# A change to a kernel

A Trainium2 kernel in Tile for eight cores. Each change is traced through the code before it is run; then its result is given, and at the end why.

## The inputs

From the reference program:

~~~python
kernel_name = 'mk_adaln_d1_jaxref_r8_e5762d'
~~~

The reference program's inputs, by name, type and shape, before any split over the cores:

~~~text
L0_attn_x: bfloat16 [8, 512, 128]
L0_attn_W_in: bfloat16 [4, 128, 776]
L0_attn_conv_w: bfloat16 [4, 512, 4]
L0_attn_conv_b: bfloat16 [4, 512]
L0_attn_dt_bias: bfloat16 [4, 8]
L0_attn_A_log: bfloat16 [4, 8]
L0_attn_D: bfloat16 [4, 8]
L0_attn_gate_norm_w: bfloat16 [4, 256]
L0_attn_W_out: bfloat16 [4, 256, 128]
L0_attn_block_norm_w: bfloat16 [4, 128]
L0_attn_final_norm_w: bfloat16 [128]
L0_ffn_norm_weight: bfloat16 [128]
L0_ffn_router_w: bfloat16 [8, 128]
L0_ffn_sw1: bfloat16 [128, 512]
L0_ffn_sb1: bfloat16 [512]
L0_ffn_sw2: bfloat16 [512, 128]
L0_ffn_sb2: bfloat16 [128]
L0_ffn_ew1: bfloat16 [8, 128, 512]
L0_ffn_eb1: bfloat16 [8, 512]
L0_ffn_ew2: bfloat16 [8, 512, 128]
L0_ffn_eb2: bfloat16 [8, 128]
L0_c: bfloat16 [8, 128]
L0_wmod: bfloat16 [128, 768]
~~~

## The kernel

This version passes the check below. Lines that stand in the diff are not repeated here, as marked.

~~~python
from concourse import mybir
import concourse.bass as bass
ACT = mybir.ActivationFunctionType
ALU = mybir.AluOpType
F32 = mybir.dt.float32
BF = mybir.dt.bfloat16
# ... lines 7 to 12 stand in the diff
def kernel(tc, ins, outs):
# ... lines 14 to 20 stand in the diff
        tc.tile_pool(name="ps", bufs=1, space=bass.MemoryType.PSUM) as pp,
# ... lines 22 to 121 stand in the diff
        V.tensor_scalar(chalf[:], ccol[:], 0.5, None, ALU.mult)
        sil = cp.tile([128, 1], F32, name="sil")
        V.scalar_tensor_tensor(sil[:], cth[:], 1.0, chalf[:], ALU.add, ALU.mult)
        silp = [cp.tile([128, 128], BF, name=f"silp{i}") for i in range(3)]
        rem = sil
        for i in range(3):
            hb = cp.tile([128, 1], BF, name=f"silb{i}")
            V.tensor_copy(hb[:], rem[:])
            V.tensor_copy(silp[i][:], hb[:].to_broadcast([128, 128]))
            if i < 2:
                nr = cp.tile([128, 1], F32, name=f"silr{i}")
# ... lines 133 to 139 stand in the diff
            S.copy(mod[:].rearrange("p s d -> p (s d)")[:, a:b], mp[:, 0:b - a])
# ... lines 141 to 207 stand in the diff
        state = [None] * NL
# ... lines 209 to 218 stand in the diff
            o0 = c * CT
            S.copy(H[:, 3 + o0:3 + o0 + CT], tp[:])
# ... lines 221 to 347 stand in the diff
            sq = wp.tile([128, 2, 128], BF, name="sq" + nm, tag="sq")
# ... lines 349 to 377 stand in the diff
            hl = wp.tile([128, 2, 128], BF, name="hl" + nm, tag="hl")
            V.tensor_copy(hl[:, 0], nf[:])
            V.tensor_sub(hl[:, 1], nf[:], hl[:, 0])
# ... lines 381 to 392 stand in the diff
            m8 = wp.tile([128, 8], F32, name="m8" + nm, tag="m8")
            V.max(m8[:], pr[:])
            cm = wp.tile([128, 8], F32, name="cm" + nm, tag="cm")
            V.scalar_tensor_tensor(cm[:], pr[:], m8[:, 1:2], pr[:], ALU.is_ge, ALU.mult)
            sw = wp.tile([128, 1], F32, name="sw" + nm, tag="sw")
            V.reduce_sum(sw[:], cm[:], axis=mybir.AxisListType.X)
            V.tensor_scalar(sw[:], sw[:], 1e-6, None, ALU.add)
            V.reciprocal(sw[:], sw[:])
            cb_ = cp.tile([128, 8], F32, name="cb" + nm)
            V.tensor_scalar(cb_[:], cm[:], sw[:], None, ALU.mult)
            combs[c] = cb_
            cbb = wp.tile([128, 8], BF, name="cbb" + nm, tag="cbb")
# ... lines 405 to 420 stand in the diff
            if nxt < NL * NC and tick >= nxt * PERIOD:
                live.append(run(nxt))
                nxt += 1
            for g_ in list(live):
                try:
                    next(g_)
# ... lines 427 to 457 stand in the diff
                else:
                    V.scalar_tensor_tensor(accs[c][:], ep[:], combs[c][:, e:e + 1], accs[c][:], ALU.mult, ALU.add)
# ... lines 460 to 466 stand in the diff
            (recv,) = cc.sems
            cc.remote_dma_broadcast_einops(every[:], mine[:].rearrange("p c d -> p (c d)"), remote_sem=recv, repeat="R p f -> S p R f")
            cc.wait_inc(recv, 16, acquire=[every[:]])
        for r in range(8):
            nc.sync.dma_start(out=out[r].rearrange("(c p) d -> p c d", p=128), in_=every[:, r, :].rearrange("p (c d) -> p c d", d=128))
~~~

## The check

Each version is built for the chip and then run in the instruction-level simulator with its race detector on. The run must end, and the outputs must be finite and agree with the reference within bounds. A version can fail by a data race, a semaphore race, a deadlock, NaN or inf, wrong values, a read of memory that it has not written, or a refusal by the build. The simulator fills memory that was never written with NaN and refuses most reads of bytes that still belong to an earlier tile. Tile gives a tile its slot at its first write; tiles of one tag take their slots in the order in which the code first writes them, while other ready work may be reordered; a deadlock over slots is found when the kernel is built.

## Change 1, to the kernel above

~~~diff
--- before.py
+++ after.py
@@ -7,6 +7,7 @@
 NL = 4
 NC = 4
 CT = 128
+PERIOD = 4
 def input_shard_spec():
     sh = ("core_a", "core_b", "hbm")
     return {"L0_attn_x": (sh, None, None), "L0_c": (sh, None)}
@@ -14,7 +15,7 @@
     nc = tc.nc
     V, S, G, T = nc.vector, nc.scalar, nc.gpsimd, nc.tensor
     out = outs[0]
-    x_d = ins["L0_attn_x"]
+    I = {k[3:]: v[:] for k, v in ins.items()}
     with (
         tc.tile_pool(name="const", bufs=1) as cp,
         tc.tile_pool(name="work", bufs=4) as wp,
@@ -22,100 +23,89 @@
     ):
         def misc(shape, dt, name):
             return pp.tile(shape, dt, name=name, tag="misc", bufs=3)
+        ones = cp.tile([128, 512], BF, name="ones")
+        V.memset(ones[:], 1.0)
+        for i in range(14):
+            wps = pp.tile([128, 512], F32, name=f"warm{i}", tag="pA")
+            T.matmul(wps[:], lhsT=ones[:, 0:128], rhs=ones[:], start=True, stop=True)
         xin = cp.tile([128, NC, 128], BF, name="xin")
-        nc.sync.dma_start(out=xin[:], in_=x_d[0].rearrange("(c p) d -> p c d", p=128))
+        nc.sync.dma_start(out=xin[:], in_=I["attn_x"][0].rearrange("(c p) d -> p c d", p=128))
         ccol = cp.tile([128, 1], BF, name="ccol")
-        nc.scalar.dma_start(out=ccol[:], in_=ins["L0_c"][:].rearrange("o d -> d o"))
+        nc.sync.dma_start(out=ccol[:], in_=I["c"].rearrange("o d -> d o"))
         wmod = cp.tile([128, 768], BF, name="wmod")
-        nc.scalar.dma_start(out=wmod[:], in_=ins["L0_wmod"][:, :])
-        wi_raw, cwb = [], []
-        for l in range(NL):
-            t = cp.tile([128, 776], BF, name=f"wir{l}")
-            nc.sync.dma_start(out=t[:], in_=ins["L0_attn_W_in"][l])
-            wi_raw.append(t)
-            t2 = cp.tile([128, 512, 4], BF, name=f"cwb{l}")
-            nc.gpsimd.dma_start(
-                out=t2[:].rearrange("p c k -> p (c k)"),
-                in_=ins["L0_attn_conv_w"][l].rearrange("c k -> (c k)").partition_broadcast(128),
-            )
-            cwb.append(t2)
-        rows = cp.tile([64, 128], BF, name="rows")
-        V.memset(rows[:], 0.0)
-        nc.scalar.dma_start(out=rows[0:4, :], in_=ins["L0_attn_block_norm_w"][:, :])
-        nc.scalar.dma_start(out=rows[4:12, :], in_=ins["L0_attn_gate_norm_w"][:].rearrange("l (g p) -> (l g) p", p=128))
-        nc.scalar.dma_start(out=rows[12:16, :], in_=ins["L0_ffn_sb1"][:].rearrange("(g p) -> g p", p=128))
-        nc.scalar.dma_start(out=rows[16:48, :], in_=ins["L0_ffn_eb1"][:].rearrange("e (g p) -> (e g) p", p=128))
-        nc.scalar.dma_start(out=rows[48:56, :], in_=ins["L0_ffn_router_w"][:, :])
-        cbrow = cp.tile([1, NL, 512], BF, name="cbrow")
-        nc.scalar.dma_start(out=cbrow[:], in_=ins["L0_attn_conv_b"][:].unsqueeze(0))
-        dtbrow = cp.tile([1, NL, 8], BF, name="dtbrow")
-        nc.scalar.dma_start(out=dtbrow[:], in_=ins["L0_attn_dt_bias"][:].unsqueeze(0))
+        nc.sync.dma_start(out=wmod[:], in_=I["wmod"])
+        rows = cp.tile([12, 128], BF, name="rows")
+        nc.sync.dma_start(out=rows[0:4, :], in_=I["attn_block_norm_w"])
+        nc.sync.dma_start(out=rows[4:12, :], in_=I["attn_gate_norm_w"].rearrange("l (g p) -> (l g) p", p=128))
+        wi_raw = [cp.tile([128, 776], BF, name=f"wir{l}") for l in range(NL)]
+        cwb = [cp.tile([128, 512, 4], BF, name=f"cwb{l}") for l in range(NL)]
+        def load_w(l, eng):
+            eng.dma_start(out=wi_raw[l][:], in_=I["attn_W_in"][l])
+            eng.dma_start(out=cwb[l][:].rearrange("p c k -> p (c k)"), in_=I["attn_conv_w"][l].rearrange("c k -> (c k)").partition_broadcast(128))
+        load_w(0, nc.gpsimd)
+        cbz = cp.tile([128, NL, 512], BF, name="cbz")
+        G.memset(cbz[:, 0].bitcast(mybir.dt.uint32), 0)
+        V.memset(cbz[:, 1:4].bitcast(mybir.dt.uint32), 0)
+        nc.gpsimd.dma_start(out=cbz[0:1], in_=I["attn_conv_b"].unsqueeze(0))
+        dtbz = cp.tile([128, NL, 8], BF, name="dtbz")
+        V.memset(dtbz[:], 0.0)
+        nc.gpsimd.dma_start(out=dtbz[0:1], in_=I["attn_dt_bias"].unsqueeze(0))
         alb = cp.tile([128, NL, 8], BF, name="alb")
-        nc.scalar.dma_start(out=alb[:].rearrange("p l h -> p (l h)"), in_=ins["L0_attn_A_log"][:].rearrange("l h -> (l h)").partition_broadcast(128))
+        nc.gpsimd.dma_start(out=alb[:].rearrange("p l h -> p (l h)"), in_=I["attn_A_log"].rearrange("l h -> (l h)").partition_broadcast(128))
         Db = cp.tile([128, NL, 8], BF, name="Db")
-        nc.scalar.dma_start(out=Db[:].rearrange("p l h -> p (l h)"), in_=ins["L0_attn_D"][:].rearrange("l h -> (l h)").partition_broadcast(128))
-        fwb = cp.tile([128, 128], BF, name="fwb")
-        nc.scalar.dma_start(out=fwb[:], in_=ins["L0_attn_final_norm_w"][:].partition_broadcast(128))
-        nwb = cp.tile([128, 128], BF, name="nwb")
-        nc.scalar.dma_start(out=nwb[:], in_=ins["L0_ffn_norm_weight"][:].partition_broadcast(128))
+        nc.gpsimd.dma_start(out=Db[:].rearrange("p l h -> p (l h)"), in_=I["attn_D"].rearrange("l h -> (l h)").partition_broadcast(128))
         wo_raw = cp.tile([128, NL, 2, 128], BF, name="wo_raw")
         for l in range(NL):
-            nc.sync.dma_start(out=wo_raw[:, l], in_=ins["L0_attn_W_out"][l].rearrange("(g p) d -> p g d", p=128))
+            nc.sync.dma_start(out=wo_raw[:, l], in_=I["attn_W_out"][l].rearrange("(g p) d -> p g d", p=128))
+            if l > 0:
+                load_w(l, nc.sync)
+        fwb = cp.tile([128, 128], BF, name="fwb")
+        nc.sync.dma_start(out=fwb[:], in_=I["attn_final_norm_w"].partition_broadcast(128))
+        nwb = cp.tile([128, 128], BF, name="nwb")
+        nc.sync.dma_start(out=nwb[:], in_=I["ffn_norm_weight"].partition_broadcast(128))
+        rows2 = cp.tile([44, 128], BF, name="rows2")
+        nc.sync.dma_start(out=rows2[0:4, :], in_=I["ffn_sb1"].rearrange("(g p) -> g p", p=128))
+        nc.sync.dma_start(out=rows2[4:36, :], in_=I["ffn_eb1"].rearrange("e (g p) -> (e g) p", p=128))
+        nc.sync.dma_start(out=rows2[36:44, :], in_=I["ffn_router_w"])
         sw1 = cp.tile([128, 512], BF, name="sw1")
-        nc.sync.dma_start(out=sw1[:], in_=ins["L0_ffn_sw1"][:, :])
+        nc.sync.dma_start(out=sw1[:], in_=I["ffn_sw1"])
         sw2 = cp.tile([128, 4, 128], BF, name="sw2")
-        nc.sync.dma_start(out=sw2[:], in_=ins["L0_ffn_sw2"][:].rearrange("(g p) o -> p g o", p=128))
+        nc.sync.dma_start(out=sw2[:], in_=I["ffn_sw2"].rearrange("(g p) o -> p g o", p=128))
         ew1 = cp.tile([128, 8, 512], BF, name="ew1")
-        nc.sync.dma_start(out=ew1[:], in_=ins["L0_ffn_ew1"][:].rearrange("e d h -> d e h"))
+        nc.sync.dma_start(out=ew1[:], in_=I["ffn_ew1"].rearrange("e d h -> d e h"))
         ew2 = cp.tile([128, 8, 4, 128], BF, name="ew2")
-        for e in range(8):
-            nc.sync.dma_start(out=ew2[:, e], in_=ins["L0_ffn_ew2"][e].rearrange("(g p) o -> p g o", p=128))
-        sb2row = cp.tile([1, 128], BF, name="sb2row")
-        nc.scalar.dma_start(out=sb2row[:], in_=ins["L0_ffn_sb2"][:].unsqueeze(0))
-        eb2 = cp.tile([8, 128], BF, name="eb2")
-        nc.scalar.dma_start(out=eb2[:], in_=ins["L0_ffn_eb2"][:, :])
-        ones = cp.tile([128, 128], BF, name="ones")
-        V.memset(ones[:], 1.0)
+        nc.sync.dma_start(out=ew2[:].rearrange("p e g o -> p (e g) o"), in_=I["ffn_ew2"].rearrange("e (g p) o -> p (e g) o", p=128))
+        b2z = cp.tile([128, 2, 128], BF, name="b2z")
+        V.memset(b2z[:].bitcast(mybir.dt.uint32), 0)
+        nc.sync.dma_start(out=b2z[0:1, 0, :], in_=I["ffn_sb2"].unsqueeze(0))
+        nc.sync.dma_start(out=b2z[0:8, 1, :], in_=I["ffn_eb2"])
         mhalf = cp.tile([128, 4], F32, name="mhalf")
         V.memset(mhalf[:], -0.5)
         ident = cp.tile([128, 128], BF, name="ident")
-        G.affine_select(out=ident[:], in_=ones[:], pattern=[[1, 128]], compare_op=ALU.is_equal, fill=0.0, base=0, channel_multiplier=-1)
+        G.affine_select(out=ident[:], in_=ones[:, 0:128], pattern=[[1, 128]], compare_op=ALU.is_equal, fill=0.0, base=0, channel_multiplier=-1)
+        orow = cp.tile([128, 128], BF, name="orow")
+        V.memset(orow[:], 0.0)
+        V.memset(orow[0:1, :], 1.0)
         tri = cp.tile([128, 128], BF, name="tri")
-        G.affine_select(out=tri[:], in_=ones[:], pattern=[[1, 128]], compare_op=ALU.is_ge, fill=0.0, base=0, channel_multiplier=-1)
-        selhv = cp.tile([16, 8], F32, name="selhv")
-        onesf = cp.tile([128, 64], F32, name="onesf")
-        V.memset(onesf[:], 1.0)
-        s8a = cp.tile([16, 8], F32, name="s8a")
-        G.affine_select(out=s8a[:], in_=onesf[0:16, 0:8], pattern=[[1, 8]], compare_op=ALU.is_equal, fill=0.0, base=0, channel_multiplier=-1)
-        G.affine_select(out=selhv[:], in_=onesf[0:16, 0:8], pattern=[[1, 8]], compare_op=ALU.is_equal, fill=0.0, base=8, channel_multiplier=-1)
-        V.tensor_add(selhv[:], selhv[:], s8a[:])
-        sel = cp.tile([16, 8, 128], BF, name="sel")
-        V.tensor_copy(sel[:], selhv[:].unsqueeze(2).to_broadcast([16, 8, 128]))
-        lomask = cp.tile([16, 1], F32, name="lomask")
-        G.affine_select(out=lomask[:], in_=onesf[0:16, 0:1], pattern=[[0, 1]], compare_op=ALU.is_ge, fill=0.0, base=-8, channel_multiplier=1)
-        V.tensor_scalar(lomask[:], lomask[:], -1.0, None, ALU.mult)
-        NVM = 4
-        vml = []
-        for i in range(NVM):
-            t = cp.tile([128, 128], BF, name=f"vml{i}")
+        G.affine_select(out=tri[:], in_=ones[:, 0:128], pattern=[[1, 128]], compare_op=ALU.is_ge, fill=0.0, base=0, channel_multiplier=-1)
+        s8 = cp.tile([128, 2, 8], BF, name="s8")
+        for j in range(2):
+            G.affine_select(out=s8[:, j], in_=ones[:, 0:8], pattern=[[1, 8]], compare_op=ALU.is_equal, fill=0.0, base=32 * j, channel_multiplier=-1)
+        s8s = cp.tile([128, 8], F32, name="s8s")
+        V.tensor_add(s8s[:], s8[:, 0], s8[:, 1])
+        sel = cp.tile([128, 8, 128], BF, name="sel")
+        V.tensor_copy(sel[:], s8s[:].unsqueeze(2).to_broadcast([128, 8, 128]))
+        vml = [cp.tile([128, 128], BF, name=f"vml{i}") for i in range(4)]
+        for t in vml:
             V.memset(t[:], 0.0)
-            t3 = t[64:128, :].rearrange("p (b two) -> p b two", two=2)
-            G.affine_select(out=t3, in_=ones[64:128, :].rearrange("p (b two) -> p b two", two=2), pattern=[[1, 64], [0, 2]], compare_op=ALU.is_equal, fill=0.0, base=0, channel_multiplier=-1)
-            vml.append(t)
+        rep2 = ident[64:128, 64:128].unsqueeze(2).to_broadcast([64, 64, 2])
+        for t in vml:
+            V.tensor_copy(t[64:128, :].rearrange("p (b two) -> p b two", two=2), rep2)
+        mrow = cp.tile([128, 128], BF, name="mrow")
+        V.tensor_scalar(mrow[64:128, :].rearrange("p (b two) -> p b two", two=2), tri[64:128, 64:128].unsqueeze(2).to_broadcast([64, 64, 2]), -1.0, 30000.0, ALU.add, ALU.mult)
         vmr = cp.tile([128, 8, 128], BF, name="vmr")
-        V.memset(vmr[:], 0.0)
-        V.tensor_scalar(vmr[0:16], sel[:], -1.0, None, ALU.mult)
-        zer = cp.tile([128, 128], BF, name="zer")
-        V.memset(zer[:], 0.0)
-        mrow = cp.tile([128, 128], BF, name="mrow")
-        G.affine_select(out=mrow[64:128, :].rearrange("p (b two) -> p b two", two=2), in_=zer[64:128, :].rearrange("p (b two) -> p b two", two=2), pattern=[[1, 64], [0, 2]], compare_op=ALU.is_ge, fill=-30000.0, base=0, channel_multiplier=-1)
+        V.tensor_scalar(vmr[0:64], sel[0:64], -1.0, None, ALU.mult)
         V.tensor_copy(vmr[64:128], mrow[64:128, :].unsqueeze(1).to_broadcast([64, 8, 128]))
-        cps = misc([128, 64], BF, "cps")
-        T.transpose(cps[:], rows[:], ident[0:64, 0:64])
-        cols = cp.tile([128, 64], F32, name="cols")
-        V.tensor_copy(cols[:], cps[:])
-        rwT = cp.tile([128, 8], BF, name="rwT")
-        V.tensor_copy(rwT[:], cps[:, 48:56])
         cth = cp.tile([128, 1], F32, name="cth")
         S.activation(cth[:], ccol[:], ACT.Tanh, scale=0.5)
         chalf = cp.tile([128, 1], F32, name="chalf")
@@ -133,7 +123,7 @@
                 V.tensor_sub(nr[:], rem[:], hb[:])
                 rem = nr
         mod = cp.tile([128, 6, 128], F32, name="mod")
-        for half, (a, b) in enumerate(((0, 512), (512, 768))):
+        for half, (a, b) in enumerate(((0, 384), (384, 768))):
             mp = misc([128, 512], F32, f"modp{half}")
             for i in range(3):
                 T.matmul(mp[:, 0:b - a], lhsT=silp[i][:], rhs=wmod[:, a:b], start=(i == 0), stop=(i == 2))
@@ -141,67 +131,57 @@
         sa, ca, ga, sbm, cbm, gb = [mod[:, i, :] for i in range(6)]
         ca1 = cp.tile([128, 128], F32, name="ca1")
         V.tensor_scalar(ca1[:], ca, 1.0, None, ALU.add)
-        cb1 = cp.tile([128, 128], F32, name="cb1")
-        V.tensor_scalar(cb1[:], cbm, 1.0, None, ALU.add)
-        def floor_gate(src, name):
-            s = cp.tile([128, 128], F32, name=name + "s")
-            V.tensor_scalar(s[:], src, 0.0, 2.0, ALU.is_ge, ALU.mult)
-            m = cp.tile([128, 128], F32, name=name + "m")
-            V.tensor_scalar(m[:], src, -1.0, 0.25, ALU.mult, ALU.max)
-            V.tensor_max(m[:], m[:], src)
-            g = cp.tile([128, 128], F32, name=name + "g")
-            V.scalar_tensor_tensor(g[:], s[:], -1.0, m[:], ALU.add, ALU.mult)
-            return g
-        gag = floor_gate(ga, "ga")
-        gbg = floor_gate(gb, "gb")
-        gf = cp.tile([128, 128], F32, name="gf")
-        V.tensor_mul(gf[:], gag[:], fwb[:])
+        cps = misc([128, 12], BF, "cps")
+        T.transpose(cps[:], rows[:], ident[0:12, 0:12])
+        cols = cp.tile([128, 12], F32, name="cols")
+        V.tensor_copy(cols[:], cps[:])
         negA = cp.tile([128, NL, 8], F32, name="negA")
         S.activation(negA[:], alb[:], ACT.Exp)
         V.tensor_scalar(negA[:], negA[:], -1.0, None, ALU.mult)
-        wz, wk, wo, Dbc = [], [], [], []
-        for l in range(NL):
-            w = cp.tile([128, 776], BF, name=f"wi{l}")
-            V.tensor_scalar(w[:], wi_raw[l][:], cols[:, l:l + 1], None, ALU.mult)
-            wz.append(w)
-            k4 = cp.tile([128, 4, 512], BF, name=f"wk{l}")
-            for k in range(4):
-                eng = V if l == 0 else G
-                eng.tensor_mul(k4[:, k, :], w[:, 256:768], cwb[l][:, :, k])
-            wk.append(k4)
-            o = cp.tile([128, 2, 128], BF, name=f"wo{l}")
+        wz = [cp.tile([128, 776], BF, name=f"wi{l}") for l in range(NL)]
+        wk = [cp.tile([128, 4, 512], BF, name=f"wk{l}") for l in range(NL)]
+        wo = [cp.tile([128, 2, 128], BF, name=f"wo{l}") for l in range(NL)]
+        Dbc = [cp.tile([128, 8, 32], BF, name=f"Dbc{l}") for l in range(NL)]
+        def prep_a(l):
+            V.tensor_scalar(wz[l][:], wi_raw[l][:], cols[:, l:l + 1], None, ALU.mult)
+        def prep_k(l, k, eng):
+            eng.tensor_mul(wk[l][:, k, :], wz[l][:, 256:768], cwb[l][:, :, k])
+        def prep_b(l):
             for g in range(2):
-                V.tensor_scalar(o[:, g, :], wo_raw[:, l, g, :], cols[:, 4 + 2 * l + g:5 + 2 * l + g], None, ALU.mult)
-            wo.append(o)
-            d = cp.tile([128, 8, 32], BF, name=f"Dbc{l}")
-            G.tensor_scalar(d[:], Db[:, l, :].unsqueeze(2).to_broadcast([128, 8, 32]), 0.5, None, ALU.mult)
-            Dbc.append(d)
+                V.tensor_scalar(wo[l][:, g, :], wo_raw[:, l, g, :], cols[:, 4 + 2 * l + g:5 + 2 * l + g], None, ALU.mult)
+            V.tensor_scalar(Dbc[l][:], Db[:, l, :].unsqueeze(2).to_broadcast([128, 8, 32]), 4.0, None, ALU.mult)
         hnT = []
         for l in range(NL):
             t = cp.tile([128, 3 + 512], BF, name=f"hnT{l}")
             V.memset(t[:, 0:3], 0.0)
             hnT.append(t)
-        def rsqrt(src, eps, name, n=1):
-            t = wp.tile([128, n], F32, name=name + "_e", tag="rse", bufs=8)
-            V.tensor_scalar(t[:], src, 1.0, eps, ALU.mult, ALU.add)
-            r = wp.tile([128, n], F32, name=name + "_r", tag="rsr", bufs=12)
-            G.tensor_tensor(r[:], t[:], mhalf[:, 0:n], ALU.pow)
+        def rsqrt(src, eps, name):
+            if eps is not None:
+                t = wp.tile([128, 1], F32, name=name + "_e", tag="rse", bufs=8)
+                V.tensor_scalar(t[:], src, eps, None, ALU.add)
+                src = t[:]
+            r = wp.tile([128, 1], F32, name=name + "_r", tag="rsr", bufs=12)
+            G.tensor_tensor(r[:], src, mhalf[:, 0:1], ALU.pow)
             return r
-        def layernorm(src, scale1, shift, name):
+        def ln_stats(src, name):
             st = wp.tile([128, 6], F32, name=name + "st", tag="lnst")
             V.bn_stats(st[:], src)
             mv = wp.tile([128, 2], F32, name=name + "mv", tag="lnmv")
             V.bn_aggr(mv[:], st[:])
-            r = rsqrt(mv[:, 1:2], 1e-5, name)
+            return mv, rsqrt(mv[:, 1:2], 1e-5, name)
+        def ln_apply(dst, src, mv, r, scale1, shift, name):
             t = wp.tile([128, 128], F32, name=name + "t", tag="lnt")
             V.tensor_scalar(t[:], src, mv[:, 0:1], r[:], ALU.subtract, ALU.mult)
             V.tensor_mul(t[:], t[:], scale1)
-            h = wp.tile([128, 128], F32, name=name + "h", tag="h", bufs=16)
-            V.tensor_add(h[:], t[:], shift)
-            return h
-        hs = [layernorm(xin[:, c, :], ca1[:], sa, f"ln{c}") for c in range(NC)]
-        def mean_sq(src, name):
-            jk = wp.tile([128, 128], BF, name=name + "jk", tag="jk")
+            V.tensor_add(dst, t[:], shift)
+        hs = []
+        for c in range(NC):
+            t = cp.tile([128, 129], F32, name=f"hs{c}")
+            V.memset(t[:, 128:129], float((128 * 1e-5) ** 0.5))
+            hs.append(t)
+        lns = [ln_stats(xin[:, c, :], f"ln{c}") for c in range(NC)]
+        def mean_sq(src, n, name):
+            jk = wp.tile([128, n], BF, name=name + "jk", tag="jk")
             ss = wp.tile([128, 1], F32, name=name + "ss", tag="ss")
             S.activation(jk[:], src, ACT.Square, scale=float(128 ** -0.5), accum_out=ss[:])
             return ss
@@ -209,10 +189,12 @@
         def block(l, c):
             nm = f"_{l}_{c}"
             h = hs[c]
-            ss = mean_sq(h[:], "n" + nm)
-            r1 = rsqrt(ss[:], 1e-5, "r1" + nm)
+            if l == 0:
+                ln_apply(h[:, 0:128], xin[:, c, :], *lns[c], ca1[:], sa, f"ln{c}")
+            ss = mean_sq(h[:], 129, "n" + nm)
+            r1 = rsqrt(ss[:], None, "r1" + nm)
             hn = wp.tile([128, 128], BF, name="hn" + nm, tag="hn")
-            V.tensor_scalar(hn[:], h[:], r1[:], None, ALU.mult)
+            V.tensor_scalar(hn[:], h[:, 0:128], r1[:], None, ALU.mult)
             tp = misc([128, 128], BF, "tp" + nm)
             T.transpose(tp[:], hn[:], ident[:])
             H = hnT[l]
@@ -221,127 +203,120 @@
             hc = H[:, 3 + o0:3 + o0 + CT]
             yield
             dtp = misc([128, 8], F32, "dtp" + nm)
-            T.matmul(dtp[:], lhsT=ones[0:1, :], rhs=dtbrow[:, l, :], start=True, stop=False)
+            T.matmul(dtp[:], lhsT=orow[:], rhs=dtbz[:, l, :], start=True, stop=False)
             T.matmul(dtp[:], lhsT=hc, rhs=wz[l][:, 768:776], start=False, stop=True)
-            yield
-            pA = pp.tile([128, 512], F32, name="pA" + nm, tag="pA")
-            W = wk[l]
-            for r0 in (256, 384):
-                T.matmul(pA[:, r0:r0 + 128], lhsT=cbrow[:, l, r0:r0 + 128], rhs=ones[0:1, :], start=True, stop=False)
-                for k in range(4):
-                    T.matmul(pA[:, r0:r0 + 128], lhsT=W[:, k, r0:r0 + 128], rhs=H[:, o0 + k:o0 + k + CT], start=False, stop=(k == 3))
-            T.matmul(pA[:, 0:256], lhsT=ones[0:1, :], rhs=cbrow[:, l, 0:256], start=True, stop=False)
-            for k in range(4):
-                T.matmul(pA[:, 0:256], lhsT=H[:, o0 + k:o0 + k + CT], rhs=W[:, k, 0:256], start=False, stop=(k == 3))
-            pZ = pp.tile([128, 2, 128], F32, name="pZ" + nm, tag="pZ")
-            for g in range(2):
-                T.matmul(pZ[:, g, :], lhsT=wz[l][:, g * 128:(g + 1) * 128], rhs=hc, start=True, stop=True)
-            yield
             sm = lambda n, w=8: wp.tile([128, w], F32, name=n + nm, tag=n)
             ax = sm("ax")
             S.activation(ax[:], dtp[:], ACT.Abs)
             u = sm("u")
             S.activation(u[:], ax[:], ACT.Exp, scale=-1.0)
-            t1 = sm("t1")
-            V.tensor_scalar(t1[:], u[:], 0.13, -0.44, ALU.mult, ALU.add)
-            t2 = sm("t2")
-            V.tensor_mul(t2[:], t1[:], u[:])
-            y0 = sm("y0")
-            V.scalar_tensor_tensor(y0[:], t2[:], 1.0, u[:], ALU.add, ALU.mult)
+            sq0 = sm("sq0")
+            S.activation(sq0[:], u[:], ACT.Square, scale=0.565685425, bias=sqb[:])
             e0 = sm("e0")
-            S.activation(e0[:], y0[:], ACT.Exp, scale=-1.0)
+            S.activation(e0[:], sq0[:], ACT.Exp, bias=seb[:])
             q = sm("q")
             V.scalar_tensor_tensor(q[:], u[:], 1.0, e0[:], ALU.add, ALU.mult)
             y1 = sm("y1")
-            V.scalar_tensor_tensor(y1[:], q[:], -1.0, y0[:], ALU.add, ALU.add)
+            V.scalar_tensor_tensor(y1[:], q[:], -0.21875, sq0[:], ALU.add, ALU.subtract)
             dt = sm("dt")
             V.scalar_tensor_tensor(dt[:], dtp[:], 0.0, y1[:], ALU.max, ALU.add)
-            dt8 = sm("dt8")
-            V.tensor_scalar(dt8[:], dt[:], 0.125, None, ALU.mult)
             a = sm("a")
             V.tensor_mul(a[:], dt[:], negA[:, l, :])
-            ahl = wp.tile([128, 2, 2, 8], BF, name="ahl" + nm, tag="ahl")
-            V.tensor_scalar(ahl[:, 0], a[:].unsqueeze(1).to_broadcast([128, 2, 8]), -80.0, None, ALU.max)
-            V.scalar_tensor_tensor(ahl[:, 1], a[:].unsqueeze(1).to_broadcast([128, 2, 8]), -80.0, ahl[:, 0], ALU.max, ALU.subtract)
-            ahi, alo = ahl[:, 0].rearrange("p a b -> p (a b)"), ahl[:, 1].rearrange("p a b -> p (a b)")
-            yield
-            csr = misc([16, 128], F32, "csr" + nm)
-            T.matmul(csr[:], lhsT=ahi, rhs=tri[:], start=True, stop=False)
-            T.matmul(csr[:], lhsT=alo, rhs=tri[:], start=False, stop=True)
+            ahl = wp.tile([128, 2, 8], BF, name="ahl" + nm, tag="ahl")
+            V.tensor_scalar(ahl[:, 0], a[:], -80.0, None, ALU.max)
+            V.scalar_tensor_tensor(ahl[:, 1], a[:], -80.0, ahl[:, 0], ALU.max, ALU.subtract)
+            yield
+            pA = pp.tile([128, 512], F32, name="pA" + nm, tag="pA")
+            W = wk[l]
+            T.matmul(pA[:, 0:256], lhsT=orow[:], rhs=cbz[:, l, 0:256], start=True, stop=False)
+            for r0 in (256, 384):
+                T.matmul(pA[:, r0:r0 + 128], lhsT=cbz[:, l, r0:r0 + 128], rhs=orow[:], start=False, stop=False)
+            for k in range(4):
+                hk = H[:, o0 + k:o0 + k + CT]
+                T.matmul(pA[:, 0:256], lhsT=hk, rhs=W[:, k, 0:256], start=False, stop=False)
+                for r0 in (256, 384):
+                    T.matmul(pA[:, r0:r0 + 128], lhsT=W[:, k, r0:r0 + 128], rhs=hk, start=False, stop=(k == 3 and r0 == 384))
+            pZ = pp.tile([128, 2, 128], F32, name="pZ" + nm, tag="pZ")
+            for g in range(2):
+                T.matmul(pZ[:, g, :], lhsT=wz[l][:, g * 128:(g + 1) * 128], rhs=hc, start=(g == 0), stop=(g == 1))
+            yield
+            csr = misc([128, 128], F32, "csr" + nm)
+            for j in range(2):
+                T.matmul(csr[:], lhsT=ahl[:, j].unsqueeze(1).to_broadcast([128, 16, 8]), rhs=tri[:], start=(j == 0), stop=(j == 1))
+            vm = vml[c]
+            S.copy(vm[0:8, :], csr[0:8, :])
+            V.tensor_sub(vm[32:40, :], csr[0:8, :], vm[0:8, :])
             cst = misc([128, 16], F32, "cst" + nm)
-            T.matmul(cst[:, 0:8], lhsT=tri[:], rhs=ahi[:, 0:8], start=True, stop=False)
-            T.matmul(cst[:, 0:8], lhsT=tri[:], rhs=alo[:, 0:8], start=False, stop=True)
-            T.matmul(cst[:, 8:16], lhsT=ones[:], rhs=ahi[:, 0:8], start=True, stop=False)
-            T.matmul(cst[:, 8:16], lhsT=ones[:], rhs=alo[:, 0:8], start=False, stop=True)
+            for j in range(2):
+                T.matmul(cst[:, 0:8], lhsT=tri[:], rhs=ahl[:, j], start=(j == 0), stop=False)
+            for j in range(2):
+                T.matmul(cst[:, 8:16], lhsT=ones[:, 0:128], rhs=ahl[:, j], start=False, stop=(j == 1))
             ec = sm("ec", 16)
             S.activation(ec[:], cst[:], ACT.Exp)
             yield
-            vm = vml[c]
-            csh = wp.tile([16, 128], BF, name="csh" + nm, tag="csh")
-            S.copy(csh[:], csr[:])
-            V.scalar_tensor_tensor(vm[0:16, :], csh[:], lomask[:], csr[:], ALU.mult, ALU.add)
             arg = pp.tile([128, 8, 128], F32, name="arg" + nm, tag="arg")
             for hh in range(2):
                 T.matmul(arg[:, 4 * hh:4 * hh + 4, :], lhsT=vm[:], rhs=vmr[:, 4 * hh:4 * hh + 4, :], start=True, stop=False)
                 for hd in range(4 * hh, 4 * hh + 4):
-                    T.matmul(arg[:, hd, :], lhsT=sel[:, hd, :], rhs=vm[0:16, :], start=False, stop=(hd % 4 == 3))
-            L = wp.tile([128, 8, 128], BF, name="L" + nm, tag="L")
-            S.activation(L[:], arg[:], ACT.Exp)
-            yield
+                    T.matmul(arg[:, hd, :], lhsT=sel[:, hd, :], rhs=vm[:], start=False, stop=(hd % 4 == 3))
             th = wp.tile([128, 512], F32, name="th" + nm, tag="th")
             S.activation(th[:], pA[:], ACT.Tanh, scale=0.5)
             sx = wp.tile([128, 512], BF, name="sx" + nm, tag="sx")
             V.scalar_tensor_tensor(sx[:], th[:], 1.0, pA[:], ALU.add, ALU.mult)
+            L = wp.tile([128, 8, 128], BF, name="L" + nm, tag="L")
+            S.activation(L[:], arg[:], ACT.Exp)
             tz = wp.tile([128, 2, 128], F32, name="tz" + nm, tag="tz")
             S.activation(tz[:], pZ[:], ACT.Tanh, scale=0.5)
             zs = wp.tile([128, 2, 128], BF, name="zs" + nm, tag="zs")
             V.scalar_tensor_tensor(zs[:], tz[:], 1.0, pZ[:], ALU.add, ALU.mult)
-            yield
             xs3 = sx[:, 0:256].rearrange("p (h q) -> p h q", h=8)
             Bf, Cf = sx[:, 256:384], sx[:, 384:512]
             X = wp.tile([128, 8, 32], BF, name="X" + nm, tag="X")
-            G.tensor_mul(X[:], xs3, dt8[:].unsqueeze(2).to_broadcast([128, 8, 32]))
+            G.tensor_mul(X[:], xs3, dt[:].unsqueeze(2).to_broadcast([128, 8, 32]))
             xD = wp.tile([128, 8, 32], BF, name="xD" + nm, tag="xD")
             G.tensor_mul(xD[:], xs3, Dbc[l][:])
+            yield
             gp = misc([128, 128], F32, "gp" + nm)
             T.matmul(gp[:], lhsT=Bf, rhs=Cf, start=True, stop=True)
             gm = wp.tile([128, 128], BF, name="gm" + nm, tag="gm")
             V.tensor_mul(gm[:], gp[:], tri[:])
-            M = wp.tile([128, 8, 128], BF, name="M" + nm, tag="M")
-            V.tensor_mul(M[:], L[:], gm[:].unsqueeze(1).to_broadcast([128, 8, 128]))
-            yield
-            Y = pp.tile([128, 2, 128], F32, name="Y" + nm, tag="Y")
-            xDf = xD[:].rearrange("p h q -> p (h q)")
+            btp = None
+            if c < NC - 1:
+                btp = misc([128, 128], BF, "btp" + nm)
+                T.transpose(btp[:], Bf, ident[:])
+                bt = wp.tile([128, 128], BF, name="bt" + nm, tag="bt")
+                S.copy(bt[:], btp[:])
             if c > 0:
                 yo = misc([128, 8, 32], F32, "yo" + nm)
                 T.matmul(yo[:], lhsT=Cf, rhs=state[l][:], start=True, stop=True)
                 U = wp.tile([128, 8, 32], BF, name="U" + nm, tag="U")
                 V.tensor_mul(U[:], yo[:], ec[:, 0:8].unsqueeze(2).to_broadcast([128, 8, 32]))
                 Uf = U[:].rearrange("p h q -> p (h q)")
-            for g in range(2):
-                T.matmul(Y[:, g, :], lhsT=xDf[:, g * 128:(g + 1) * 128], rhs=ident[:], start=True, stop=False)
-                if c > 0:
-                    T.matmul(Y[:, g, :], lhsT=Uf[:, g * 128:(g + 1) * 128], rhs=ident[:], start=False, stop=False)
-                for hd in range(4 * g, 4 * g + 4):
-                    p0 = 32 * (hd % 4)
-                    T.matmul(Y[p0:p0 + 32, g, :], lhsT=X[:, hd, :], rhs=M[:, hd, :], start=False, stop=True, tile_position=(0, p0))
+            M = wp.tile([128, 8, 128], BF, name="M" + nm, tag="M")
+            V.tensor_mul(M[:], L[:], gm[:].unsqueeze(1).to_broadcast([128, 8, 128]))
             yield
             if c < NC - 1:
-                btp = misc([128, 128], BF, "btp" + nm)
-                T.transpose(btp[:], Bf, ident[:])
-                bt = wp.tile([128, 128], BF, name="bt" + nm, tag="bt")
-                S.copy(bt[:], btp[:])
                 Xe = wp.tile([128, 8, 32], BF, name="Xe" + nm, tag="Xe")
                 G.tensor_mul(Xe[:], X[:], L[:, :, 127:128].to_broadcast([128, 8, 32]))
                 sp = misc([128, 8, 32], F32, "sp" + nm)
-                T.matmul(sp[:], lhsT=bt[:], rhs=Xe[:], start=True, stop=(c == 0))
                 if c > 0:
                     Sg = wp.tile([128, 8, 32], BF, name="Sg" + nm, tag="Sg")
                     G.tensor_mul(Sg[:], state[l][:], ec[:, 8:16].unsqueeze(2).to_broadcast([128, 8, 32]))
-                    T.matmul(sp[:], lhsT=ident[:], rhs=Sg[:], start=False, stop=True)
+                    T.matmul(sp[:], lhsT=ident[:], rhs=Sg[:], start=True, stop=False)
+                T.matmul(sp[:], lhsT=bt[:], rhs=Xe[:], start=(c == 0), stop=True)
                 st = wp.tile([128, 8, 32], BF, name="st" + nm, tag=f"st{l}", bufs=2)
                 S.copy(st[:], sp[:])
                 state[l] = st
+            Y = pp.tile([128, 2, 128], F32, name="Y" + nm, tag="Y")
+            xDf = xD[:].rearrange("p h q -> p (h q)")
+            for g in range(2):
+                T.matmul(Y[:, g, :], lhsT=xDf[:, g * 128:(g + 1) * 128], rhs=ident[:], start=(g == 0), stop=False)
+            if c > 0:
+                for g in range(2):
+                    T.matmul(Y[:, g, :], lhsT=Uf[:, g * 128:(g + 1) * 128], rhs=ident[:], start=False, stop=False)
+            for hd in range(8):
+                p0 = 32 * (hd % 4)
+                T.matmul(Y[p0:p0 + 32, hd // 4, :], lhsT=X[:, hd, :], rhs=M[:, hd, :], start=False, stop=(hd >= 4), tile_position=(0, p0))
             yield
             yg = wp.tile([128, 2, 128], BF, name="yg" + nm, tag="yg")
             V.tensor_mul(yg[:], Y[:], zs[:])
@@ -349,29 +324,58 @@
             S.activation(sq[:], yg[:], ACT.Square)
             op = misc([128, 129], F32, "op" + nm)
             for g in range(2):
-                T.matmul(op[:, 0:128], lhsT=yg[:, g, :], rhs=wo[l][:, g, :], start=(g == 0), stop=(g == 1))
+                T.matmul(op[:, 128:129], lhsT=sq[:, g, :], rhs=ones[:, 0:1], start=(g == 0), stop=False)
             for g in range(2):
-                T.matmul(op[:, 128:129], lhsT=sq[:, g, :], rhs=ones[:, 0:1], start=(g == 0), stop=(g == 1))
+                T.matmul(op[:, 0:128], lhsT=yg[:, g, :], rhs=wo[l][:, g, :], start=False, stop=(g == 1))
             m2 = sm("m2", 1)
-            V.tensor_scalar(m2[:], op[:, 128:129], 1.0 / 256, 4e-5, ALU.mult, ALU.add)
+            V.tensor_scalar(m2[:], op[:, 128:129], 1.0 / 256, 256e-5, ALU.mult, ALU.add)
             r2 = wp.tile([128, 1], F32, name="r2" + nm, tag="rsr", bufs=12)
             G.tensor_tensor(r2[:], m2[:], mhalf[:, 0:1], ALU.pow)
-            hnew = wp.tile([128, 128], F32, name="h" + nm, tag="h", bufs=16)
-            V.scalar_tensor_tensor(hnew[:], op[:, 0:128], r2[:], h[:], ALU.mult, ALU.add)
-            hs[c] = hnew
-        x1s, nT, combs, combT = [None] * NC, [None] * NC, [None] * NC, [None] * NC
+            V.scalar_tensor_tensor(h[:, 0:128], op[:, 0:128], r2[:], h[:, 0:128], ALU.mult, ALU.add)
+        sqb = cp.tile([128, 1], F32, name="sqb")
+        V.memset(sqb[:], -0.883883476)
+        seb = cp.tile([128, 1], F32, name="seb")
+        V.memset(seb[:], -0.78125)
+        x1s, combs, combT = [None] * NC, [None] * NC, [None] * NC
+        nall = cp.tile([128, 2, 512], BF, name="nall")
+        late = {}
+        def prep_late():
+            cb1 = cp.tile([128, 128], F32, name="cb1")
+            V.tensor_scalar(cb1[:], cbm, 1.0, None, ALU.add)
+            def floor_gate(src, name):
+                s = cp.tile([128, 128], F32, name=name + "s")
+                V.tensor_scalar(s[:], src, 0.0, 2.0, ALU.is_ge, ALU.mult)
+                m = cp.tile([128, 128], F32, name=name + "m")
+                V.tensor_scalar(m[:], src, -1.0, 0.25, ALU.mult, ALU.max)
+                V.tensor_max(m[:], m[:], src)
+                g = cp.tile([128, 128], F32, name=name + "g")
+                V.scalar_tensor_tensor(g[:], s[:], -1.0, m[:], ALU.add, ALU.mult)
+                return g
+            gag = floor_gate(ga, "ga")
+            gbg = floor_gate(gb, "gb")
+            gf = cp.tile([128, 128], F32, name="gf")
+            V.tensor_mul(gf[:], gag[:], fwb[:])
+            cps2 = misc([128, 44], BF, "cps2")
+            T.transpose(cps2[:], rows2[:], ident[0:44, 0:44])
+            fcols = cp.tile([128, 36], F32, name="fcols")
+            V.tensor_copy(fcols[:], cps2[:, 0:36])
+            rwT = cp.tile([128, 8], BF, name="rwT")
+            V.tensor_copy(rwT[:], cps2[:, 36:44])
+            late.update(cb1=cb1, gbg=gbg, gf=gf, fcols=fcols, rwT=rwT)
         def post(c):
             nm = f"_p{c}"
             h = hs[c]
-            ss = mean_sq(h[:], "f" + nm)
-            r3 = rsqrt(ss[:], 1e-5, "r3" + nm)
+            ss = mean_sq(h[:], 129, "f" + nm)
+            r3 = rsqrt(ss[:], None, "r3" + nm)
             t = wp.tile([128, 128], F32, name="pt" + nm, tag="pt")
-            V.scalar_tensor_tensor(t[:], h[:], r3[:], gf[:], ALU.mult, ALU.mult)
+            V.scalar_tensor_tensor(t[:], h[:, 0:128], r3[:], late["gf"][:], ALU.mult, ALU.mult)
             x1 = cp.tile([128, 128], F32, name="x1" + nm)
             V.tensor_add(x1[:], t[:], xin[:, c, :])
             x1s[c] = x1
-            h2 = layernorm(x1[:], cb1[:], sbm, "l2" + nm)
-            s2 = mean_sq(h2[:], "g" + nm)
+            mv, r = ln_stats(x1[:], "l2" + nm)
+            h2 = wp.tile([128, 128], F32, name="h2" + nm, tag="h2")
+            ln_apply(h2[:], x1[:], mv, r, late["cb1"][:], sbm, "l2" + nm)
+            s2 = mean_sq(h2[:], 128, "g" + nm)
             r4 = rsqrt(s2[:], 1e-8, "r4" + nm)
             nf = wp.tile([128, 128], F32, name="nf" + nm, tag="nf")
             V.scalar_tensor_tensor(nf[:], h2[:], r4[:], nwb[:], ALU.mult, ALU.mult)
@@ -381,12 +385,11 @@
             tp = misc([128, 2, 128], BF, "ntp" + nm)
             T.transpose(tp[:, 0], hl[:, 0], ident[:])
             T.transpose(tp[:, 1], hl[:, 1], ident[:])
-            n2 = cp.tile([128, 2, 128], BF, name="n2" + nm)
-            S.copy(n2[:], tp[:])
-            nT[c] = n2
+            n2 = nall[:, :, c * 128:(c + 1) * 128]
+            S.copy(n2, tp[:])
             lg = misc([128, 8], F32, "lg" + nm)
-            T.matmul(lg[:], lhsT=n2[:, 0], rhs=rwT[:], start=True, stop=False)
-            T.matmul(lg[:], lhsT=n2[:, 1], rhs=rwT[:], start=False, stop=True)
+            for j in range(2):
+                T.matmul(lg[:], lhsT=n2[:, j], rhs=late["rwT"][:], start=(j == 0), stop=(j == 1))
             pr = wp.tile([128, 8], F32, name="pr" + nm, tag="pr")
             S.activation(pr[:], lg[:], ACT.Tanh, scale=0.5)
             V.tensor_scalar(pr[:], pr[:], 0.5, 0.5, ALU.mult, ALU.add)
@@ -405,16 +408,27 @@
             V.tensor_copy(cbb[:], cb_[:])
             ctp = misc([8, 128], BF, "ctp" + nm)
             T.transpose(ctp[:], cbb[:], ident[:])
-            ct = cp.tile([8, 128], BF, name="ct" + nm)
-            V.tensor_copy(ct[:], ctp[:])
+            ct = cp.tile([128, 128], BF, name="ct" + nm)
+            V.memset(ct[:], 0.0)
+            V.tensor_copy(ct[0:8, :], ctp[:])
             combT[c] = ct
+        prep_a(0)
+        for k in range(4):
+            prep_k(0, k, V if k < 3 else G)
+        prep_b(0)
         def run(i):
             l, c = i // NC, i % NC
+            if l < NL - 1:
+                if c == 0:
+                    prep_a(l + 1)
+                    prep_b(l + 1)
+                prep_k(l + 1, c, G if c % 2 else V)
+            elif c == 0:
+                prep_late()
             yield from block(l, c)
             if l == NL - 1:
                 yield
                 post(c)
-        PERIOD = 4
         live = []
         tick, nxt = 0, 0
         while nxt < NL * NC or live:
@@ -427,31 +441,29 @@
                 except StopIteration:
                     live.remove(g_)
             tick += 1
-        nall = cp.tile([128, 512], BF, name="nall")
-        for c in range(NC):
-            S.copy(nall[:, c * 128:(c + 1) * 128], nT[c][:, 0])
+        fcols = late["fcols"]
         accs = [None] * NC
         cnt = 0
         for e in range(-1, 8):
             w1 = sw1[:] if e < 0 else ew1[:, e, :]
             w2 = sw2[:] if e < 0 else ew2[:, e]
-            hr = wp.tile([128, 4, 512], BF, name=f"hr{e}", tag="hr", bufs=2)
+            hr = wp.tile([128, 4, 512], BF, name=f"hr{e}", tag="hr", bufs=3)
             for g in range(4):
-                fp = pp.tile([128, 512], F32, name=f"fp{e}_{g}", tag="pA" if g % 2 else "pZ")
-                T.matmul(fp[:], lhsT=w1[:, g * 128:(g + 1) * 128], rhs=nall[:], start=True, stop=True)
-                bcol = cols[:, 12 + g:13 + g] if e < 0 else cols[:, 16 + 4 * e + g:17 + 4 * e + g]
+                fp = pp.tile([128, 512], F32, name=f"fp{e}_{g}", tag=("pA", "pZ", "Y")[cnt % 3])
+                T.matmul(fp[:], lhsT=w1[:, g * 128:(g + 1) * 128], rhs=nall[:, 0], start=True, stop=True)
+                bi = g if e < 0 else 4 + 4 * e + g
                 if cnt % 2:
-                    S.activation(hr[:, g, :], fp[:], ACT.Relu, bias=bcol)
+                    S.activation(hr[:, g, :], fp[:], ACT.Relu, bias=fcols[:, bi:bi + 1])
                 else:
-                    V.tensor_scalar(hr[:, g, :], fp[:], bcol, 0.0, ALU.add, ALU.max)
+                    V.tensor_scalar(hr[:, g, :], fp[:], fcols[:, bi:bi + 1], 0.0, ALU.add, ALU.max)
                 cnt += 1
             for c in range(NC):
                 ep = misc([128, 128], F32, f"ep{e}_{c}")
                 for g in range(4):
                     T.matmul(ep[:], lhsT=hr[:, g, c * 128:(c + 1) * 128], rhs=w2[:, g, :], start=(g == 0), stop=(e >= 0 and g == 3))
                 if e < 0:
-                    T.matmul(ep[:], lhsT=ones[0:1, :], rhs=sb2row[:], start=False, stop=False)
-                    T.matmul(ep[:], lhsT=combT[c][:], rhs=eb2[:], start=False, stop=True)
+                    T.matmul(ep[:], lhsT=orow[:], rhs=b2z[:, 0], start=False, stop=False)
+                    T.matmul(ep[:], lhsT=combT[c][:], rhs=b2z[:, 1], start=False, stop=True)
                     a0 = cp.tile([128, 128], F32, name=f"acc{c}")
                     S.copy(a0[:], ep[:])
                     accs[c] = a0
@@ -460,7 +472,7 @@
         mine = cp.tile([128, NC, 128], BF, name="mine")
         for c in range(NC):
             t = wp.tile([128, 128], F32, name=f"fo{c}", tag="fo")
-            V.tensor_mul(t[:], accs[c][:], gbg[:])
+            V.tensor_mul(t[:], accs[c][:], late["gbg"][:])
             V.tensor_add(mine[:, c, :], t[:], x1s[c][:])
         every = cp.tile([128, 8, NC * 128], BF, name="every")
         with tc.collective(replica_groups=[list(range(8))], shared_outs=[every[:]], sems=1) as cc:
~~~

### Trace

1. Hunks in order.
 - Head: `PERIOD = 4` becomes global; `I` strips three characters from the keys.
 - Set-up: 14 warm matmuls on tag `pA`, loads regrouped over the sync and gpsimd queues, zero-padded `cbz`, `dtbz`, `b2z`, `orow`, `rows` split into `rows` and `rows2`, and `sel`/`vml`/`vmr` on a new partition layout.
 - `modp` is split 384/384; weight prep becomes `prep_a`, `prep_k`, `prep_b`; `hs` becomes four [128,129] tiles.
 - `block`: new softplus, one start flag per PSUM bank, broadcast `lhsT` for `csr`, stages reordered, `h` updated in place.
 - Tail: `prep_late`, `nall` filled in `post`, `hr` bufs 3, `fp` over three tags.

2. Names. `k[3:]` turns "L0_attn_x" into "attn_x" and "L0_c" into "c"; every `I[...]` used equals an old key without "L0_". The `ew2` load merges `(e g)`: the e step 512*128 equals 4 times the g step 128*128, so the merge is one dimension and its order matches `ew2[:, e]`.

3. PSUM space. `misc` has 3 banks, `pA`, `pZ`, `Y` one each, and `arg` [128,8,128] F32 is 4 KiB, two banks: 8 in all. The [128,512] `fp` is exactly 2 KiB and fits the `Y` and `pZ` banks. The warm tiles have one accessor each, all on TensorE, so each slot frees after its matmul and the next follows.

4. Are the accumulation groups right with one start per bank? The Trainium skill (PSUM page) says a first matmul clears the written bits of the whole 2 KiB bank on its quadrants, and a later one without the flag overwrites where the bit is clear.
 - `pA`: start on columns 0:256, then `cbz` into 256:384 and 384:512 with start=False: clear bits, so overwrite; the 4 k trips add.
 - `pZ`: start at g=0, g=1 overwrites. `cst`: columns 0:8 start at j=0 and add at j=1; columns 8:16 overwrite, then add.
 - `op`: column 128 starts, its second adds; 0:128 overwrites at g=0 and adds at g=1.
 - `Y`: g=0 starts, g=1 overwrites, then `Uf` adds, then the 32-partition products add on set bits.
 - `sp`: c=0 starts with `bt`; c=1,2 start with `Sg` and `bt` adds.
 - `arg`: each `hh` covers exactly one bank and starts it.
 The earlier form restarted within shared banks only after the earlier group ended; the new form holds too.

5. Does the new decay layout compute the same? `s8` with base 32*j and multiplier -1 is one where p = 32j + h. `sel` is thus nonzero on rows 0-7 and 32-39, zero elsewhere. `csr` takes `ahl[:, j]` broadcast to [128,16,8], so rows repeat every 8 and rows 0-7 hold the head sums. `vm[0:8]` gets the bf16 high part, `vm[32:40]` the remainder; rows 8-31 and 40-63 stay zero from `V.memset(t[:], 0.0)`. First product: -cs(s) from `vmr[0:64]` plus `rep2` times `mrow`. Second: `sel` over all 128 rows of `vm`, rows 64-127 of `sel` being zero, gives cs(t). `mrow` is (tri-1)*30000: 0 or -30000 by pairs; within a pair `gm` applies `tri`. The values agree.

6. Unwritten bytes in that part? Only `mrow[64:128]` is written, and only that is read. `vmr[0:64]` and `vmr[64:128]` cover all rows. `cbz`, `dtbz`, `b2z`, `orow` and `ct` are cleared over 128 rows before their partial writes, and the overlapping DMA is ordered by Tile's dependencies. Column 128 of `hs` is set at creation and never overwritten, since updates write `h[:, 0:128]`.

7. Legality. `V.tensor_sub(vm[32:40, :], csr[0:8, :], vm[0:8, :])` has one PSUM input and one SBUF input, both from partition 0, with output at 32: the two-SBUF-inputs hang rule does not apply, nor the limit of one PSUM tensor. `X`, `xD`, `Xe`, `Sg` on GpSimd read SBUF only. The uint32 memsets cover even counts of bf16 at aligned starts. The 3-D zero-step stationary operand is an element step along the partition; the skill does not name a bar on step 0, so the builder's acceptance of it remains a small doubt.

8. Softplus. `sq0` = (0.565685425u - 0.883883476)^2 = 0.32u^2 - u + 0.78125, so y0 = u - 0.32u^2 = 0.78125 - sq0. `e0` with bias -0.78125 is exp(-y0). `y1` = q - 0.21875 - sq0 = q - 1 + y0: the Newton step. At u=1, y0 = 0.68 against 0.693; the error after the step is near 1e-4. `sqb` and `seb` are filled after `def block` but before any generator runs.

9. Scales. `sx` is twice silu, so B, C and x give 8; `dt8` is gone, and `Dbc` moves from 0.5 to 4.0, making `xD` 8 times too. `zs` doubles, so `yg` is 16 times true where it was 2 times. Eps moves from 4e-5 to 256e-5, the square of 16 times 1e-5. In `mean_sq`, column 128 squared over 128 is 128e-5/128 = 1e-5, replacing the eps given as None; `h2` keeps its own 1e-8.

10. Order over ticks. Block i starts at tick 4i with stages 0 to 7. `pA` is written at 4i+2 and read at 4i+4; the next write is at 4i+6. The state from c is made at 4i+6; c+1 reads it at 4i+9 and 4i+10. `h` ends at 4i+7; layer l+1 reads it at 4i+16. `prep_k(l+1, c)` runs for c=0..3 before block (l+1,0) at tick 4(4l+4), after `prep_a` at c=0; layer 0 is prepared before the loop. `prep_late` precedes block (3,0), and `post` follows block 12's end.

11. Can slots deadlock? Every `misc` tile of `block` is consumed within its own stage: `tp`, `dtp` through `dt`, `csr`, `cst`, `gp`, `btp`, `yo`, `sp`, `op`. No reader waits for a later `misc` tile. `rsr` has 12: four for `lns`, and `ln3` is read at tick 12, when `r1` of blocks 0-3 and `r2` of blocks 0 and 1 make 10. `lnmv` has 4 for four early statistics, and none more until `post`. `ec`, `L` and `zs` live up to four ticks, at most two generators at once, against 4 bufs. No cycle appears.

12. Tail indices. `fcols` 36 wide: shared bias 0-3, expert 4+4e+g up to 35. `rwT` takes 36:44. `nall[:, 0]` is [128,512], filled by four `post` copies before the FFN. `b2z` row 0 meets `orow`; rows 0-7 of the second half meet `ct`. The FFN lines that the diff leaves out are unchanged. SBUF growth (padded rows, one more 4 KiB `hr`) is offset by dropping the 16-buffer `h`.

13. Weighing. No fault survives the trace. The riskiest new access is `vm` with its remainder at partitions 32-39, closed by the `sel` layout and the memset. What remains is doubt about the builder's view of the broadcast `lhsT`, ranked first as a refusal, then numerical closeness. The forecast is a pass.

Verdict before the run: it passes the check (chance of passing: 83 in 100).

### Result

The version was refused by the build.

~~~text
AssertionError: matmul: the stationary operand (lhsT) lowers to [[16, 128], [0, 16], [1, 8]], which must be a [K, M] pattern with exactly one free dimension (got 3 dims including the partition dim); slice or rearrange lhsT so its free dims merge (the compiler back end: "RHS AP can only have one free dimension")
~~~

## Trying a fix

The message gives the stationary operand as [[16, 128], [0, 16], [1, 8]]: 128 partitions at a row of 16 elements, then two free dims. It comes from `lhsT=ahl[:, j].unsqueeze(1).to_broadcast([128, 16, 8])` in the `csr` matmul, which the change introduced. A step of 0 over 16 and a step of 1 over 8 cannot merge into one run, and exactly one free dimension is allowed. Step 7 left this operand as a doubt. A repair has to supply one free dim. Both readers take only `csr[0:8, :]`, so the plain `ahl[:, j]`, with M = 8, is enough and needs no copy of the repeated columns. No other printed `lhsT` holds two unmergeable free dims.

~~~diff
--- before.py
+++ after.py
@@ -241,7 +241,7 @@
                 T.matmul(pZ[:, g, :], lhsT=wz[l][:, g * 128:(g + 1) * 128], rhs=hc, start=(g == 0), stop=(g == 1))
             yield
-            csr = misc([128, 128], F32, "csr" + nm)
+            csr = misc([8, 128], F32, "csr" + nm)
             for j in range(2):
-                T.matmul(csr[:], lhsT=ahl[:, j].unsqueeze(1).to_broadcast([128, 16, 8]), rhs=tri[:], start=(j == 0), stop=(j == 1))
+                T.matmul(csr[:], lhsT=ahl[:, j], rhs=tri[:], start=(j == 0), stop=(j == 1))
             vm = vml[c]
             S.copy(vm[0:8, :], csr[0:8, :])
~~~

`ahl[:, j]` lowers to 128 partitions and one run of 8, and `csr` becomes [8, 128], exactly the rows that `S.copy` and `V.tensor_sub` read. The head sums are unchanged, and the tile still takes one `misc` bank. The remaining risk is a fault that the refusal hid, in the new softplus, the shared-bank accumulation groups or the slot order; none shows in the printed code, so a pass is likely. Chance of passing: 83 in 100.

The patched version passed the check.

The run confirms that the `csr` operand was the only bar to the check; the patched version was not run on a chip. The patch cures the fault. It gives up the part of the change that spread the product over 128 stationary columns: `csr` is now [8, 128], and the 15 further copies of the head sums, which no line read, are gone. No other place to mend shows in the printed code.

## Why change 1 failed

The rule that decides the case comes from the build's message: the stationary operand must be a [K, M] pattern with exactly one free dimension. The removed lines kept it: `a[:].unsqueeze(1).to_broadcast([128, 2, 8])` was only a Vector input, written out into `ahl`, and `ahi` was the contiguous `"p a b -> p (a b)"` view of that copy.

On a chip. The build refuses this version, so no program exists and nothing reaches a chip.

The trace in hindsight. Step 7 reached the line and left it open: "The 3-D zero-step stationary operand is an element step along the partition", with acceptance called "a small doubt". Step 13 ranked that doubt first as a refusal, yet the forecast was a pass. Step 7 asked only whether step 0 is barred. It did not write out the free dimensions as step and count and ask whether they merge into one.

Step 5 used the broadcast for its values alone, and noted that "rows 0-7 hold the head sums", which was also the way to the repair. The printed diff held the clue: the removed code wrote the repetition out before giving it to `lhsT`, and other `lhsT` operands, such as `W[:, k, r0:r0 + 128]`, `X[:, hd, :]` and `vm[:]`, each have one free run. Moving a broadcast from a Vector input to `lhsT` was the new use to test.

The scales of 8 and 16, the eight PSUM banks and the ten `rsr` tiles hold when recounted. Step 12 is wrong in one aside: padding `cbz`, `dtbz`, `b2z` and `ct` to 128 rows is no SBUF growth, since a tile of few partitions already reserves its bytes on all 128. The trace named no second fault, and the patched version showed none in the check.

To carry over. When a change gives a matmul's `lhsT` a new view, such as a broadcast, write its pattern as [step, count] pairs and check that the free dimensions merge into one; a step of 0 with a count above 1, ahead of a run of step 1, does not.
